# A change to a kernel

A Trainium2 kernel in Tile. Each change is traced through the code before it is run; then its result is given, and at the end why.

## The reference

~~~python
import numpy as np
import jax
import jax.numpy as jnp
def _softmax(x, axis=-1):
    return jax.nn.softmax(x, axis=axis)
def _gelu(x):
    return jax.nn.gelu(x, approximate=True)
def _silu(x):
    return jax.nn.silu(x)
def _sigmoid(x):
    return jax.nn.sigmoid(x)
def _layernorm(x, axis=-1, eps=1e-05):
    m = jnp.mean(x, axis=axis, keepdims=True)
    v = jnp.var(x, axis=axis, keepdims=True)
    return (x - m) / jnp.sqrt(v + eps)
def _scatter_add(tgt, idx, src, axis=0):
    return tgt.at[idx].add(src)
def _segment_sum(src, seg, n):
    return jax.ops.segment_sum(src, seg, n)
kernel_name = 'mk_macaron_d1_jaxref_r4_16e6c2'
def setup_inputs(seed: int=0):
    np.random.seed(seed)
    _w = jnp.asarray
    def _L0_attn_setup():
        import jax, jax.numpy as jnp
        import numpy as np
        B, T, C = (4, 1024, 256)
        H = 16
        LS = 64
        EPS = 1e-06
        def rmsnorm(x, w):
            xf = x.astype(jnp.float32)
            y = xf * jax.lax.rsqrt(jnp.mean(xf * xf, axis=-1, keepdims=True) + EPS)
            return y.astype(x.dtype) * w
        key = jax.random.key(seed)
        k1, k2, k3 = jax.random.split(key, 3)
        x = jax.random.normal(k1, (B, T, C), dtype=jnp.float32)
        w_qkv = jax.random.normal(k2, (C, 3 * C), dtype=jnp.float32) * (1.0 / np.sqrt(C))
        ln_w = jnp.ones((C,), dtype=jnp.float32)
        w_proj = jax.random.normal(k3, (C, C), dtype=jnp.float32) * (1.0 / np.sqrt(C))
        return {'x': x, 'w_qkv': w_qkv, 'ln_w': ln_w, 'w_proj': w_proj}
    _L0_attn_in = _L0_attn_setup()
    def _L0_ffn_setup():
        import jax, jax.numpy as jnp
        import numpy as np
        B, S, H = (4, 512, 256)
        E, K = (8, 2)
        I_R, I_S = (4 * H, 8 * H)
        CAP_FACTOR = 1.25
        SCALE = 1.0
        key = jax.random.key(seed)
        ks = jax.random.split(key, 9)
        std = 0.02
        return {'x': jax.random.normal(ks[0], (B, S, H), jnp.float32), 'router_w': std * jax.random.normal(ks[1], (E, H), jnp.float32), 'rg': std * jax.random.normal(ks[2], (E, H, I_R), jnp.float32), 'ru': std * jax.random.normal(ks[3], (E, H, I_R), jnp.float32), 'rd': std * jax.random.normal(ks[4], (E, I_R, H), jnp.float32), 'sg': std * jax.random.normal(ks[5], (H, I_S), jnp.float32), 'su': std * jax.random.normal(ks[6], (H, I_S), jnp.float32), 'sd': std * jax.random.normal(ks[7], (I_S, H), jnp.float32)}
    _L0_ffn_in = _L0_ffn_setup()
    _d = {'L0_attn_x': _L0_attn_in['x'], 'L0_attn_w_qkv': _L0_attn_in['w_qkv'], 'L0_attn_ln_w': _L0_attn_in['ln_w'], 'L0_attn_w_proj': _L0_attn_in['w_proj'], 'L0_ffn_router_w': _L0_ffn_in['router_w'], 'L0_ffn_rg': _L0_ffn_in['rg'], 'L0_ffn_ru': _L0_ffn_in['ru'], 'L0_ffn_rd': _L0_ffn_in['rd'], 'L0_ffn_sg': _L0_ffn_in['sg'], 'L0_ffn_su': _L0_ffn_in['su'], 'L0_ffn_sd': _L0_ffn_in['sd']}
    _x0 = _d['L0_attn_x']
    _d['L0_attn_x'] = jax.random.normal(jax.random.fold_in(jax.random.key(seed), 1), (2, 2048, 256), dtype=_x0.dtype)
    del _x0
    return _d
def reference(L0_attn_x, L0_attn_w_qkv, L0_attn_ln_w, L0_attn_w_proj, L0_ffn_router_w, L0_ffn_rg, L0_ffn_ru, L0_ffn_rd, L0_ffn_sg, L0_ffn_su, L0_ffn_sd):
    def _L0_attn_ref(x, w_qkv, ln_w, w_proj):
        import jax, jax.numpy as jnp
        import numpy as np
        B, T, C = (4, 1024, 256)
        H = 16
        LS = 64
        EPS = 1e-06
        def rmsnorm(x, w):
            xf = x.astype(jnp.float32)
            y = xf * jax.lax.rsqrt(jnp.mean(xf * xf, axis=-1, keepdims=True) + EPS)
            return y.astype(x.dtype) * w
        Bx, Tx, Cx = x.shape
        ng = Tx // LS
        hd = Cx // H
        xg = x.reshape(Bx, ng, LS, Cx)
        qkv = jnp.einsum('bglc,cd->bgld', xg, w_qkv)
        q, k, v = jnp.split(qkv, 3, axis=-1)
        q = rmsnorm(q, ln_w)
        k = rmsnorm(k, ln_w)
        q = q.reshape(Bx, ng, LS, H, hd).transpose(0, 1, 3, 2, 4)
        k = k.reshape(Bx, ng, LS, H, hd).transpose(0, 1, 3, 2, 4)
        v = v.reshape(Bx, ng, LS, H, hd).transpose(0, 1, 3, 2, 4)
        scale = 1.0 / np.sqrt(hd)
        att = jnp.einsum('bghqd,bghkd->bghqk', q, k) * scale
        causal = jnp.tril(jnp.ones((LS, LS), dtype=bool))
        att = jnp.where(causal, att, -jnp.finfo(att.dtype).max)
        att = jax.nn.softmax(att, axis=-1)
        y = jnp.einsum('bghqk,bghkd->bghqd', att, v)
        y = y.transpose(0, 1, 3, 2, 4).reshape(Bx, Tx, Cx)
        return jnp.einsum('btc,cd->btd', y, w_proj)
    def _L0_ffn_ref(x, router_w, rg, ru, rd, sg, su, sd):
        import jax, jax.numpy as jnp
        import numpy as np
        B, S, H = (4, 512, 256)
        E, K = (8, 2)
        I_R, I_S = (4 * H, 8 * H)
        CAP_FACTOR = 1.25
        SCALE = 1.0
        b, s, h = x.shape
        T = b * s
        capacity = max(int(CAP_FACTOR * T / E), 1)
        xf = x.reshape(T, h)
        eps = jnp.finfo(x.dtype).eps
        xn = xf * jax.lax.rsqrt(jnp.mean(xf * xf, axis=-1, keepdims=True) + eps)
        logits = xn @ router_w.T
        probs = jax.nn.softmax(logits, axis=-1)
        topk_p, topk_i = jax.lax.top_k(probs, K)
        rw = topk_p / jnp.sum(topk_p, axis=-1, keepdims=True)
        one_hot = jax.nn.one_hot(topk_i, E, dtype=x.dtype)
        mask = one_hot.sum(1)
        wdense = (one_hot * rw[..., None]).sum(1)
        sel = mask.T.astype(bool)
        order = jnp.argsort(~sel, axis=1, stable=True)
        dispatch = order[:, :capacity]
        count = sel.sum(axis=1)
        valid = (jnp.arange(capacity)[None, :] < count[:, None]).astype(x.dtype)
        xg = xf[dispatch]
        gate = jax.nn.silu(jnp.einsum('ech,ehi->eci', xg, rg))
        up = jnp.einsum('ech,ehi->eci', xg, ru)
        eout = jnp.einsum('eci,eih->ech', gate * up, rd)
        w = jnp.take_along_axis(wdense.T, dispatch, axis=1)
        contrib = eout * (w * valid)[..., None]
        routed = jnp.zeros_like(xf).at[dispatch.reshape(-1)].add(contrib.reshape(-1, h))
        shared = jax.nn.silu(x @ sg) * (x @ su) @ sd
        return shared + SCALE * routed.reshape(b, s, h)
    x = L0_attn_x
    x = x + 0.5 * _L0_ffn_ref(_layernorm(x, axis=-1), L0_ffn_router_w, L0_ffn_rg, L0_ffn_ru, L0_ffn_rd, L0_ffn_sg, L0_ffn_su, L0_ffn_sd)
    x = x + _L0_attn_ref(_layernorm(x, axis=-1), L0_attn_w_qkv, L0_attn_ln_w, L0_attn_w_proj)
    x = x + 0.5 * _L0_ffn_ref(_layernorm(x, axis=-1), L0_ffn_router_w, L0_ffn_rg, L0_ffn_ru, L0_ffn_rd, L0_ffn_sg, L0_ffn_su, L0_ffn_sd)
    return x
_drawn_inputs = setup_inputs
def setup_inputs(seed=0):
    import zlib
    import numpy as np
    out = dict(_drawn_inputs(seed))
    spreads = {'L0_attn_ln_w': (1.0, 0.2)}
    factors = {'L0_ffn_router_w': 3.758, 'L0_ffn_rg': 3.293, 'L0_ffn_ru': 3.254, 'L0_ffn_rd': 3.248}
    for name, (base, spread) in spreads.items():
        noise = np.random.default_rng([zlib.crc32(name.encode()), seed]).standard_normal(out[name].shape)
        drawn = base * np.exp(spread * noise) if base else spread * noise
        out[name] = jnp.asarray(drawn.astype(out[name].dtype))
    for name, factor in factors.items():
        out[name] = (out[name] * factor).astype(out[name].dtype)
    return out
~~~

## The kernel

This version passes the check below.

~~~python
from contextlib import ExitStack
import concourse.bass as bass
import concourse.tile as tile
from concourse import mybir
from concourse._compat import with_exitstack
from concourse.masks import make_identity
F32 = mybir.dt.float32
F32R = mybir.dt.float32r
F16 = mybir.dt.float16
BF16 = mybir.dt.bfloat16
I32 = mybir.dt.int32
U32 = mybir.dt.uint32
AF = mybir.ActivationFunctionType
ALU = mybir.AluOpType
AX = mybir.AxisListType
PSUM = bass.MemoryType.PSUM
DRAM = bass.MemoryType.DRAM
P = 128
H = 256
T = 4096
NB = 8
BT = 512
E = 8
CAP = 640
IR = 1024
IS = 2048
LN_EPS = 1e-5
RMS_EPS = 1.1920929e-07
SUBS = ((0, 384), (384, 256))
TERMS = ((0, 0), (0, 1), (1, 0))
class Net:
    def __init__(self, ctx, tc, ins):
        self.ctx = ctx
        self.tc = tc
        self.nc = tc.nc
        self.ins = ins
        nc = self.nc
        pool = lambda name, bufs, **k: ctx.enter_context(tc.tile_pool(name=name, bufs=bufs, **k))
        self.cst = pool("cst", 1)
        self.wsh = pool("wsh", 1)
        self.tok = pool("tok", 2)
        self.sm = pool("sm", 2)
        self.dr = pool("dr", 1, space=DRAM)
        self.ps_gu = pool("ps_gu", 3, space=PSUM)
        c = self.cst
        self.ident = c.tile([P, P], F32, name="ident")
        make_identity(nc, self.ident)
        self.tri = c.tile([P, P], BF16, name="tri")
        nc.gpsimd.memset(self.tri, 1.0)
        nc.gpsimd.affine_select(
            out=self.tri, in_=self.tri, pattern=[[1, P]], compare_op=ALU.is_gt,
            fill=0.0, base=0, channel_multiplier=-1)
        self.ones = c.tile([P, P], BF16, name="ones")
        nc.gpsimd.memset(self.ones, 1.0)
        self.iota8 = c.tile([P, E], F32, name="iota8")
        for e in range(E):
            nc.gpsimd.memset(self.iota8[:, e:e + 1], float(e))
        self.mhalf = c.tile([P, 8], F32, name="mhalf")
        nc.gpsimd.memset(self.mhalf, -0.5)
    def phase(self, name, ntok, nout):
        ctx = ExitStack()
        tc = self.tc
        pool = lambda n, bufs, **k: ctx.enter_context(
            tc.tile_pool(name=f"{name}_{n}", bufs=bufs, reuse_waits="tile", **k))
        self.ntok = ntok
        self.xt = pool("xt", 2)
        self.hp = pool("hp", 2)
        self.raw = pool("raw", 2)
        self.at = pool("at", 1)
        self.ps_out = pool("po", nout, space=PSUM)
        self.ps_m = pool("pm", 5 - nout, space=PSUM)
        return ctx
    def split(self, hi, lo, src, eng="act"):
        nc = self.nc
        if eng == "act":
            nc.scalar.copy(hi, src)
        elif eng == "pool":
            nc.gpsimd.tensor_copy(hi, src)
        else:
            nc.vector.tensor_copy(hi, src)
        nc.vector.tensor_tensor(out=lo, in0=src, in1=hi.bitcast(F32), op=ALU.subtract)
    def load_router(self, router_w):
        nc = self.nc
        r = self.raw.tile([E, H], F32, name="rtr", tag="raw")
        nc.sync.dma_start(out=r, in_=router_w)
        self.rwt = self.cst.tile([P, 2, 2, E], F32R, name="rwt")
        p = self.ps_m.tile([P, 2, E], F32, name="prt", tag="m")
        for k in range(2):
            nc.tensor.transpose(p[:, k, :], r[:, k * P:(k + 1) * P], self.ident[:E, :E])
        self.split(self.rwt[:, 0], self.rwt[:, 1], p)
    def load_shared(self, sg, su, sd):
        nc = self.nc
        w = self.wsh
        self.sgu = w.tile([P, 16, 2, 2, 2, P], F32R, name="sgu")
        self.sdw = w.tile([P, 16, 2, H], F32R, name="sdw")
        for c in range(0, 16, 2):
            r = self.raw.tile([P, 2, 2, 2 * P], F32, name=f"rs{c}", tag="raw")
            for i, s in enumerate((sg, su)):
                nc.sync.dma_start(
                    out=r[:, i], in_=s[:, c * P:(c + 2) * P].rearrange("(k p) f -> p k f", p=P))
            for j in range(2):
                src = r[:, :, :, j * P:(j + 1) * P]
                self.split(self.sgu[:, c + j, 0], self.sgu[:, c + j, 1], src)
            r2 = self.raw.tile([P, 2, H], F32, name=f"rd{c}", tag="raw2")
            nc.sync.dma_start(out=r2, in_=sd[c * P:(c + 2) * P].rearrange("(k p) f -> p k f", p=P))
            self.split(self.sdw[:, c:c + 2, 0], self.sdw[:, c:c + 2, 1], r2)
    def layernorm(self, x, X):
        nc = self.nc
        st = self.sm.tile([P, 4, 6], F32, name="st", tag="st")
        mv = self.sm.tile([P, 4, 2], F32, name="mv", tag="mv")
        rstd = self.sm.tile([P, 4], F32, name="rstd", tag="rstd")
        for t in range(4):
            nc.vector.bn_stats(out=st[:, t, :], in_=x[:, t, :])
        for t in range(4):
            nc.vector.bn_aggr(out=mv[:, t, :], in_=st[:, t, :])
        ve = self.sm.tile([P, 4], F32, name="ve", tag="ve")
        nc.vector.tensor_scalar_add(ve, mv[:, :, 1], LN_EPS)
        nc.gpsimd.tensor_tensor(out=rstd, in0=ve, in1=self.mhalf[:, :4], op=ALU.pow)
        for t in range(4):
            nc.vector.tensor_scalar(
                out=X[:, t, :], in0=x[:, t, :], scalar1=mv[:, t, 0:1], scalar2=rstd[:, t:t + 1],
                op0=ALU.subtract, op1=ALU.mult)
        return mv, rstd
    def transpose_split(self, X, hi, lo, nt, off=0):
        nc = self.nc
        for k in range(2):
            p = self.ps_m.tile([P, nt * P], F32, name="ptx", tag="m")
            for t in range(nt):
                nc.tensor.transpose(p[:, t * P:(t + 1) * P], X[:, off + t, k * P:(k + 1) * P], self.ident)
            sl = slice(off * P, (off + nt) * P)
            self.split(hi[:, k, sl], lo[:, k, sl], p)
    def front(self, x):
        X = self.tok.tile([P, 4, H], F32, name="X", tag="X")
        mv, rstd = self.layernorm(x, X)
        hi = self.xt.tile([P, 2, self.ntok], F32R, name="xhi", tag="xhi")
        lo = self.xt.tile([P, 2, self.ntok], F32R, name="xlo", tag="xlo")
        self.transpose_split(X, hi, lo, 4)
        return X, mv, rstd, hi, lo
    def route_init(self, n):
        nc = self.nc
        c = self.cst
        R = {}
        R["gidx"] = c.tile([P, 32, 2], I32, name=f"gidx{n}")
        R["valid"] = c.tile([P, 32, 2], F32, name=f"valid{n}")
        R["dl"] = c.tile([P, 32], F32, name=f"dl{n}")
        R["w"] = c.tile([P, 32, 2], F32, name=f"wt{n}")
        R["run"] = c.tile([P, E], BF16, name=f"run{n}")
        nc.gpsimd.memset(R["run"], 0.0)
        R["xg"] = self.dr.tile([E * CAP, H], F32, name=f"xg{n}")
        R["eo"] = self.dr.tile([E * CAP, H], F32, name=f"eo{n}")
        R["acc"] = self.dr.tile([T, H], F32, name=f"acc{n}")
        return R
    def route(self, R, b, X, mv, rstd, hi, lo):
        nc = self.nc
        sm = self.sm
        js = slice(b * 4, b * 4 + 4)
        pl = self.ps_m.tile([P, 4, E], F32, name="pl", tag="m")
        for t in range(4):
            n = 0
            for k in range(2):
                for (a, w) in TERMS:
                    nc.tensor.matmul(
                        pl[:, t, :], lhsT=(hi, lo)[a][:, k, t * P:(t + 1) * P], rhs=self.rwt[:, w, k, :],
                        start=(n == 0), stop=(n == 5))
                    n += 1
        rs = sm.tile([P, 4], F32, name="rs", tag="rs")
        nc.vector.tensor_tensor(out=rs, in0=rstd, in1=rstd, op=ALU.mult)
        nc.vector.tensor_tensor(out=rs, in0=rs, in1=mv[:, :, 1], op=ALU.mult)
        nc.vector.tensor_scalar_add(rs, rs, RMS_EPS)
        nc.gpsimd.tensor_tensor(out=rs, in0=rs, in1=self.mhalf[:, :4], op=ALU.pow)
        L = sm.tile([P, 4, E], F32, name="L", tag="L")
        nc.vector.tensor_tensor(out=L, in0=pl, in1=rs.unsqueeze(2).to_broadcast([P, 4, E]), op=ALU.mult)
        mx = sm.tile([P, 4, E], F32, name="mx", tag="mx")
        ix = sm.tile([P, 4, E], U32, name="ix", tag="ix")
        for t in range(4):
            nc.vector.max(out=mx[:, t, :], in_=L[:, t, :])
            nc.vector.max_index(out=ix[:, t, :], in_max=mx[:, t, :], in_values=L[:, t, :])
        nc.vector.tensor_tensor(out=R["dl"][:, js], in0=mx[:, :, 1], in1=mx[:, :, 0], op=ALU.subtract)
        ef = sm.tile([P, 4, 2], F32, name="ef", tag="ef")
        nc.vector.tensor_copy(ef, ix[:, :, 0:2])
        oh = sm.tile([P, 4, 2, E], F32, name="oh", tag="oh")
        nc.vector.tensor_tensor(
            out=oh, in0=ef.unsqueeze(3).to_broadcast([P, 4, 2, E]),
            in1=self.iota8.unsqueeze(1).unsqueeze(1).to_broadcast([P, 4, 2, E]), op=ALU.is_equal)
        M = sm.tile([P, 4, E], BF16, name="M", tag="M")
        nc.vector.tensor_tensor(out=M, in0=oh[:, :, 0, :], in1=oh[:, :, 1, :], op=ALU.add)
        C = sm.tile([P, 4, E], BF16, name="C", tag="C")
        nc.vector.tensor_copy(C[:, 0, :], R["run"])
        for t in range(3):
            nc.vector.tensor_tensor(out=C[:, t + 1, :], in0=C[:, t, :], in1=M[:, t, :], op=ALU.add)
        nc.vector.tensor_tensor(out=R["run"], in0=C[:, 3, :], in1=M[:, 3, :], op=ALU.add)
        pp = self.ps_m.tile([P, 4, E], F32, name="pp", tag="m")
        nc.tensor.matmul(pp, lhsT=self.tri, rhs=M, start=True, stop=False)
        nc.tensor.matmul(pp, lhsT=self.ones, rhs=C, start=False, stop=True)
        pk = sm.tile([P, 4, 2, E], F32, name="pk", tag="pk")
        nc.vector.tensor_tensor(
            out=pk, in0=oh, in1=pp.unsqueeze(2).to_broadcast([P, 4, 2, E]), op=ALU.mult)
        pos = sm.tile([P, 4, 2], F32, name="pos", tag="pos")
        nc.vector.tensor_reduce(out=pos, in_=pk, axis=AX.X, op=ALU.add)
        va = R["valid"][:, js, :]
        nc.vector.tensor_scalar(out=va, in0=pos, scalar1=float(CAP), scalar2=None, op0=ALU.is_lt)
        nc.vector.tensor_scalar_min(pos, pos, float(CAP - 1))
        gf = sm.tile([P, 4, 2], F32, name="gf", tag="gf")
        nc.vector.scalar_tensor_tensor(
            out=gf, in0=ef, scalar=float(CAP), in1=pos, op0=ALU.mult, op1=ALU.add)
        nc.vector.tensor_copy(R["gidx"][:, js, :], gf)
        df = sm.tile([P, 4, 2], F32, name="df", tag="df")
        nc.vector.tensor_scalar(out=df, in0=va, scalar1=-8192.0, scalar2=8192.0, op0=ALU.mult, op1=ALU.add)
        nc.vector.tensor_tensor(out=df, in0=df, in1=gf, op=ALU.add)
        di = sm.tile([P, 4, 2], I32, name="di", tag="di")
        nc.vector.tensor_copy(di, df)
        for t in range(4):
            for k in range(2):
                nc.gpsimd.indirect_dma_start(
                    out=R["xg"][:, :],
                    out_offset=bass.IndirectOffsetOnAxis(ap=di[:, t, k:k + 1], axis=0),
                    in_=X[:, t, :], in_offset=None, bounds_check=E * CAP - 1, oob_is_err=False)
    def route_weights(self, R):
        nc = self.nc
        w = R["w"]
        e = self.sm.tile([P, 32], F32, name="we", tag="we")
        s = self.sm.tile([P, 32], F32, name="ws", tag="ws")
        nc.scalar.activation(e, R["dl"], AF.Exp)
        nc.vector.tensor_scalar_add(s, e, 1.0)
        nc.vector.reciprocal(s, s)
        nc.vector.tensor_scalar_mul(s, s, 0.5)
        nc.vector.tensor_copy(w[:, :, 0], s)
        nc.vector.tensor_tensor(out=w[:, :, 1], in0=s, in1=e, op=ALU.mult)
        nc.vector.tensor_tensor(out=w, in0=w, in1=R["valid"], op=ALU.mult)
    def gate_up(self, wc, hi, lo, t0, n, h):
        nc = self.nc
        ps = []
        for i in range(2):
            p = self.ps_gu.tile([P, n], F32, name="pgu", tag="gu")
            j = 0
            for k in range(2):
                for (w, a) in TERMS:
                    nc.tensor.matmul(
                        p, lhsT=wc[:, w, i, k, :], rhs=(hi, lo)[a][:, k, t0:t0 + n],
                        start=(j == 0), stop=(j == 5))
                    j += 1
            ps.append(p)
        s = self.hp.tile([P, BT], F32, name="sl", tag="sl")
        nc.scalar.activation(s[:, :n], ps[0], AF.Silu)
        nc.vector.tensor_tensor(out=s[:, :n], in0=s[:, :n], in1=ps[1], op=ALU.mult)
        self.split(h[0][:, t0:t0 + n], h[1][:, t0:t0 + n], s[:, :n])
    def down(self, outs, nt, h, wd, c, nch):
        nc = self.nc
        for t in range(nt):
            o = outs[t // 2][:, (t % 2) * H:(t % 2 + 1) * H]
            for j, (a, w) in enumerate(TERMS):
                nc.tensor.matmul(
                    o, lhsT=h[a][:, t * P:(t + 1) * P], rhs=wd[:, w, :],
                    start=(c == 0 and j == 0 and t % 2 == 0), stop=(c == nch - 1 and j == 2),
                    skip_group_check=True)
    def hbuf(self):
        hh = self.hp.tile([P, self.ntok], F32R, name="hh", tag="hh")
        hl = self.hp.tile([P, self.ntok], F32R, name="hl", tag="hl")
        return hh, hl
    def shared(self, R, b, x, hi, lo):
        nc = self.nc
        outs = [self.ps_out.tile([P, BT], F32, name="po", tag="po") for _ in range(2)]
        for c in range(16):
            h = self.hbuf()
            self.gate_up(self.sgu[:, c], hi, lo, 0, BT, h)
            self.down(outs, 4, h, self.sdw[:, c], c, 16)
        for i in range(2):
            nc.vector.scalar_tensor_tensor(
                out=x[:, 2 * i:2 * i + 2, :], in0=outs[i].rearrange("p (t f) -> p t f", f=H), scalar=0.5,
                in1=x[:, 2 * i:2 * i + 2, :], op0=ALU.mult, op1=ALU.add)
        nc.sync.dma_start(
            out=R["acc"][b * BT:(b + 1) * BT].rearrange("(t p) f -> p t f", p=P), in_=x)
    def experts(self, R, rg, ru, rd):
        nc = self.nc
        for e in range(E):
            xe = self.raw.tile([P, 5, H], F32, name="xe", tag="xe")
            nc.sync.dma_start(out=xe, in_=R["xg"][e * CAP:(e + 1) * CAP].rearrange("(t p) f -> p t f", p=P))
            hi = self.xt.tile([P, 2, self.ntok], F32R, name="xhi", tag="xhi")
            lo = self.xt.tile([P, 2, self.ntok], F32R, name="xlo", tag="xlo")
            for t0, n in SUBS:
                self.transpose_split(xe, hi, lo, n // P, t0 // P)
            outs = [self.ps_out.tile([P, BT], F32, name="po", tag="po") for _ in range(3)]
            for c in range(8):
                r = self.raw.tile([P, 2, 2, P], F32, name="re", tag="raw")
                for i, s in enumerate((rg, ru)):
                    nc.sync.dma_start(
                        out=r[:, i], in_=s[e, :, c * P:(c + 1) * P].rearrange("(k p) f -> p k f", p=P))
                r2 = self.raw.tile([P, H], F32, name="re2", tag="raw2")
                nc.sync.dma_start(out=r2, in_=rd[e, c * P:(c + 1) * P])
                wc = self.raw.tile([P, 2, 2, 2, P], F32R, name="wc", tag="wc")
                self.split(wc[:, 0], wc[:, 1], r)
                wd = self.raw.tile([P, 2, H], F32R, name="wd", tag="wd")
                self.split(wd[:, 0], wd[:, 1], r2)
                h = self.hbuf()
                for t0, n in SUBS:
                    self.gate_up(wc, hi, lo, t0, n, h)
                self.down(outs, 5, h, wd, c, 8)
            eo = self.raw.tile([P, 5, H], F32, name="eo", tag="xe")
            for i in range(3):
                n = 2 if i < 2 else 1
                nc.vector.tensor_copy(
                    eo[:, 2 * i:2 * i + n, :], outs[i].rearrange("p (t f) -> p t f", f=H)[:, :n, :])
            nc.sync.dma_start(out=R["eo"][e * CAP:(e + 1) * CAP].rearrange("(t p) f -> p t f", p=P), in_=eo)
    def combine(self, R, b):
        nc = self.nc
        y = self.tok.tile([P, 4, H], F32, name="y", tag="x", bufs=3)
        nc.sync.dma_start(out=y, in_=R["acc"][b * BT:(b + 1) * BT].rearrange("(t p) f -> p t f", p=P))
        for t in range(4):
            j = b * 4 + t
            for k in range(2):
                g = self.tok.tile([P, H], F32, name="gk", tag="gk", bufs=2)
                nc.gpsimd.indirect_dma_start(
                    out=g, out_offset=None, in_=R["eo"][:, :],
                    in_offset=bass.IndirectOffsetOnAxis(ap=R["gidx"][:, j, k:k + 1], axis=0))
                nc.vector.scalar_tensor_tensor(
                    out=y[:, t, :], in0=g, scalar=R["w"][:, j, k:k + 1], in1=y[:, t, :],
                    op0=ALU.mult, op1=ALU.add)
        return y
    def attn_init(self, w_qkv, ln_w, w_proj):
        nc = self.nc
        a = self.at
        self.wqkv = a.tile([P, 2, 2, 3 * H], F32R, name="wqkv")
        self.wpr = a.tile([P, 2, 2, H], F32R, name="wpr")
        for k in range(2):
            for c0, n in ((0, 2 * H), (2 * H, H)):
                r = a.tile([P, 2 * H], F32, name="rq", tag="q32")[:, :n]
                nc.sync.dma_start(out=r, in_=w_qkv[k * P:(k + 1) * P, c0:c0 + n])
                self.split(self.wqkv[:, 0, k, c0:c0 + n], self.wqkv[:, 1, k, c0:c0 + n], r)
        wp = w_proj.rearrange("(j r c) f -> r j c f", r=2, c=16)
        for k in range(2):
            r = a.tile([P, H], F32, name="rp", tag="yy")
            for j in range(8):
                nc.sync.dma_start(out=r[j * 16:(j + 1) * 16], in_=wp[k, j])
            self.split(self.wpr[:, 0, k], self.wpr[:, 1, k], r)
        self.lnw = a.tile([P, 2, H], F32, name="lnw")
        nc.sync.dma_start(out=self.lnw[:, 1, :], in_=ln_w.unsqueeze(0).to_broadcast([P, H]))
        nc.vector.tensor_scalar_mul(self.lnw[:, 0, :], self.lnw[:, 1, :], 0.25)
        self.id16 = a.tile([P, P], F16, name="id16")
        nc.vector.tensor_copy(self.id16, self.ident)
        self.mask = a.tile([P, 64], F32, name="mask")
        m2 = a.tile([P, 64], F32, name="m2")
        for m, base in ((self.mask, 0), (m2, -64)):
            nc.gpsimd.memset(m, 0.0)
            nc.gpsimd.affine_select(
                out=m, in_=m, pattern=[[-1, 64]], compare_op=ALU.is_ge, fill=-3.0e38,
                base=base, channel_multiplier=1)
        nc.vector.tensor_copy(self.mask[64:P], m2[64:P])
        self.QT = []
        self.V2 = []
        for i in range(1):
            q = a.tile([P, 8, 2, 2, 64], F16, name=f"QT{i}")
            nc.gpsimd.memset(q, 0.0)
            self.QT.append(q)
        for i in range(2):
            v = a.tile([P, 2, 2, 8, 34], F16, name=f"V2{i}")
            nc.gpsimd.memset(v[:, :, 0, :, 32:33], 1.0)
            nc.gpsimd.memset(v[:, :, 1, :, 32:33], 0.0)
            self.V2.append(v)
        self.ati = 0
    def attn_qkv(self, X, t):
        nc = self.nc
        a = self.at
        QT = self.QT[0]
        V2 = self.V2[self.ati % 2]
        self.ati += 1
        hi = a.tile([P, 2, P], F32R, name="axh")
        lo = a.tile([P, 2, P], F32R, name="axl")
        p = self.ps_m.tile([P, 2, P], F32, name="pta", tag="m")
        for k in range(2):
            nc.tensor.transpose(p[:, k, :], X[:, t, k * P:(k + 1) * P], self.ident)
        self.split(hi, lo, p)
        pqk = self.ps_m.tile([P, 2, H], F32, name="pqk", tag="m")
        pv = self.ps_m.tile([P, H], F32, name="pv", tag="m")
        for ps, c0, n in ((pqk.rearrange("p a b -> p (a b)"), 0, 2 * H), (pv, 2 * H, H)):
            i = 0
            for k in range(2):
                for (x, w) in TERMS:
                    nc.tensor.matmul(
                        ps, lhsT=(hi, lo)[x][:, k, :], rhs=self.wqkv[:, w, k, c0:c0 + n],
                        start=(i == 0), stop=(i == 5))
                    i += 1
        ss = self.sm.tile([P, 2], F32, name="ss")
        qk = a.tile([P, 2, H], F32, name="qk", tag="q32")
        for i in range(2):
            nc.scalar.activation(qk[:, i, :], pqk[:, i, :], AF.Square, accum_out=ss[:, i:i + 1])
        nc.vector.tensor_scalar(
            out=ss, in0=ss, scalar1=1.0 / H, scalar2=1e-6, op0=ALU.mult, op1=ALU.add)
        nc.gpsimd.tensor_tensor(out=ss, in0=ss, in1=self.mhalf[:, :2], op=ALU.pow)
        qp = []
        for i in range(2):
            nc.vector.scalar_tensor_tensor(
                out=qk[:, i, :], in0=pqk[:, i, :], scalar=ss[:, i:i + 1], in1=self.lnw[:, i, :],
                op0=ALU.mult, op1=ALU.mult)
            s = a.tile([P, 16, 4, 16], F16, name=f"qs{i}")
            src = qk[:, i, :].rearrange("p (h c) -> p h c", c=16).unsqueeze(2).to_broadcast([P, 16, 2, 16])
            hsel, lsel = (s[:, :, 0:2, :], s[:, :, 2:4, :]) if i == 0 else (s[:, :, 0::2, :], s[:, :, 1::2, :])
            nc.scalar.copy(hsel, src)
            nc.vector.tensor_tensor(out=lsel, in0=src, in1=hsel, op=ALU.subtract)
            qp.append(s.rearrange("p (j r) a c -> p j (r a c)", r=2))
        KT = a.tile([P, 8, P], F16, name="KT")
        for i in range(2):
            p = self.ps_m.tile([P, 8, P], F16, name="pT", tag="m")
            for j in range(8):
                nc.tensor.transpose(p[:, j, :], qp[i][:, j, :], self.id16)
            if i == 0:
                for r in range(2):
                    (nc.scalar.copy if r == 0 else nc.vector.tensor_copy)(
                        QT[r * 64:(r + 1) * 64, :, :, r, :],
                        p[r * 64:(r + 1) * 64].rearrange("p j (g q) -> p j g q", q=64))
            else:
                nc.vector.tensor_copy(KT, p)
        vs = a.tile([P, 2, H], F16, name="vs")
        nc.scalar.copy(vs[:, 0, :], pv)
        nc.vector.tensor_tensor(out=vs[:, 1, :], in0=pv, in1=vs[:, 0, :], op=ALU.subtract)
        for g in range(2):
            for d in range(2):
                nc.vector.tensor_copy(
                    V2[d * 64:(d + 1) * 64, g, :, :, 0:32],
                    vs[g * 64:(g + 1) * 64].rearrange("p l (j c) -> p l j c", c=32))
        return QT, KT, V2
    def attn_scores(self, QT, KT, S):
        nc = self.nc
        for g in range(2):
            p = self.ps_m.tile([P, 8, 64], F32, name="psc", tag="m")
            for j in range(8):
                nc.tensor.matmul(
                    p[:, j, :], lhsT=QT[:, j, g].rearrange("p r q -> p (r q)"),
                    rhs=KT[:, j, g * 64:(g + 1) * 64], start=True, stop=True)
            nc.vector.tensor_tensor(
                out=S[:, g * 8:(g + 1) * 8, :], in0=p,
                in1=self.mask.unsqueeze(1).to_broadcast([P, 8, 64]), op=ALU.add)
        mx = self.sm.tile([P, 16], F32, name="amx")
        nc.vector.tensor_reduce(out=mx, in_=S, axis=AX.X, op=ALU.max)
        nc.gpsimd.tensor_tensor(
            out=S, in0=S, in1=mx.unsqueeze(2).to_broadcast([P, 16, 64]), op=ALU.subtract)
    def attn_out(self, S, V2, y, t):
        nc = self.nc
        a = self.at
        e16 = a.tile([P, 16, 2, 64], F16, name="e16")
        nc.scalar.copy(e16[:, :, 0, :], S)
        nc.vector.tensor_tensor(out=e16[:, :, 1, :], in0=S, in1=e16[:, :, 0, :], op=ALU.subtract)
        Y = a.tile([P, 2, 8, 16], F32, name="Y", tag="yy")
        for g in range(2):
            p = self.ps_m.tile([P, 8, P], F16, name="pE", tag="m")
            for j in range(8):
                nc.tensor.transpose(
                    p[:, j, :], e16[:, g * 8 + j].rearrange("p l k -> p (l k)"), self.id16)
            ET = a.tile([P, 8, P], F16, name="ET")
            (nc.vector.tensor_copy if g == 0 else nc.scalar.copy)(ET, p)
            py = self.ps_m.tile([P, 8, 33], F32, name="py", tag="m")
            for j in range(8):
                for l in range(2):
                    nc.tensor.matmul(
                        py[:, j, :], lhsT=ET[:, j, :], rhs=V2[:, g, l, j, 0:33], start=(l == 0), stop=(l == 1))
            rc = self.sm.tile([P, 8], F32, name="rc")
            nc.vector.reciprocal(rc, py[:, :, 32])
            for r in range(2):
                sl = slice(r * 64, (r + 1) * 64)
                nc.vector.tensor_tensor(
                    out=Y[sl, g], in0=py[sl, :, r * 16:(r + 1) * 16],
                    in1=rc[sl].unsqueeze(2).to_broadcast([64, 8, 16]), op=ALU.mult)
        p = self.ps_m.tile([P, 2, 2, 64], F32, name="pyt", tag="m")
        for g in range(2):
            nc.tensor.transpose(
                p[:, g].rearrange("p r q -> p (r q)"), Y[:, g].rearrange("p j c -> p (j c)"), self.ident)
        yt = [a.tile([P, 2, 2, 64], F32R, name=f"yt{i}") for i in range(2)]
        self.split(yt[0], yt[1], p.rearrange("p g r q -> p r g q"))
        po = self.ps_m.tile([P, H], F32, name="pao", tag="m")
        i = 0
        for r in range(2):
            for (x, w) in TERMS:
                nc.tensor.matmul(
                    po, lhsT=yt[x][:, r].rearrange("p g q -> p (g q)"), rhs=self.wpr[:, w, r, :],
                    start=(i == 0), stop=(i == 5))
                i += 1
        nc.vector.tensor_tensor(out=y[:, t, :], in0=po, in1=y[:, t, :], op=ALU.add)
    def attention(self, y):
        nc = self.nc
        X = self.tok.tile([P, 4, H], F32, name="X", tag="X")
        self.layernorm(y, X)
        for t in range(0, 4, 2):
            S = self.at.tile([P, 2, 16, 64], F32, name="S")
            vs = []
            for u in range(2):
                QT, KT, V2 = self.attn_qkv(X, t + u)
                self.attn_scores(QT, KT, S[:, u])
                vs.append(V2)
            nc.scalar.activation(S, S, AF.Exp)
            for u in range(2):
                self.attn_out(S[:, u], vs[u], y, t + u)
def view(d, b):
    return d[b * BT:(b + 1) * BT].rearrange("(t p) f -> p t f", p=P)
@with_exitstack
def macaron(ctx, tc, x, w_qkv, ln_w, w_proj, router_w, rg, ru, rd, sg, su, sd, out):
    nc = tc.nc
    x = x.rearrange("b s h -> (b s) h")
    out = out.rearrange("b s h -> (b s) h")
    n = Net(ctx, tc, None)
    n.nqt = 2
    R1 = n.route_init(0)
    R2 = n.route_init(1)
    x2 = n.dr.tile([T, H], F32, name="x2")
    def load(src, b):
        xb = n.tok.tile([P, 4, H], F32, name="x", tag="x", bufs=3)
        nc.sync.dma_start(out=xb, in_=view(src, b))
        return xb
    def shared(R, src, b):
        xb = load(src, b)
        X, mv, rstd, hi, lo = n.front(xb)
        n.shared(R, b, xb, hi, lo)
    def route(R, src, b, xb=None):
        if xb is None:
            xb = load(src, b)
        X, mv, rstd, hi, lo = n.front(xb)
        n.route(R, b, X, mv, rstd, hi, lo)
        return xb, hi, lo
    with n.phase("a", BT, 2):
        zt = n.raw.tile([P, H], F32, name="zero")
        nc.gpsimd.memset(zt, 0.0)
        for R in (R1, R2):
            for e in range(2):
                nc.sync.dma_start(
                    out=R["xg"][e * 4 * CAP:(e + 1) * 4 * CAP].rearrange("(t p) f -> p t f", p=P),
                    in_=zt.unsqueeze(1).to_broadcast([P, 20, H]))
        n.load_router(router_w)
        n.load_shared(sg, su, sd)
        for b in range(6):
            if b < 5:
                xb, hi, lo = route(R1, x, b)
                n.shared(R1, b, xb, hi, lo)
            else:
                shared(R1, x, b)
            if b == 4:
                for b2 in (5, 6, 7):
                    route(R1, x, b2)
        n.route_weights(R1)
    with n.phase("b", CAP, 3):
        n.experts(R1, rg, ru, rd)
    with n.phase("c", BT, 2):
        n.attn_init(w_qkv, ln_w, w_proj)
        def att(b):
            y = n.combine(R1, b)
            n.attention(y)
            nc.sync.dma_start(out=view(x2, b), in_=y)
            route(R2, x2, b, y)
        order = [("a", 0), ("a", 1), ("s1", 6), ("a", 2), ("s1", 7), ("a", 3), ("s2", 0), ("a", 4), ("s2", 1),
                 ("a", 5), ("s2", 2), ("a", 6), ("s2", 3), ("a", 7), ("s2", 4)]
        for k, b in order:
            if k == "a":
                att(b)
            elif k == "s1":
                shared(R1, x, b)
            else:
                shared(R2, x2, b)
        n.route_weights(R2)
    with n.phase("d", CAP, 3):
        n.experts(R2, rg, ru, rd)
    with n.phase("e", BT, 2):
        for b in range(5, 8):
            shared(R2, x2, b)
        for b in range(NB):
            y = n.combine(R2, b)
            nc.sync.dma_start(out=view(out, b), in_=y)
_INS = ['L0_attn_x', 'L0_attn_w_qkv', 'L0_attn_ln_w', 'L0_attn_w_proj', 'L0_ffn_router_w', 'L0_ffn_rg',
        'L0_ffn_ru', 'L0_ffn_rd', 'L0_ffn_sg', 'L0_ffn_su', 'L0_ffn_sd']
_OUTS = [((2, 2048, 256), 'float32')]
def kernel(**inputs):
    import numpy as _np
    import concourse.bacc as _bacc
    import concourse.tile as _tile
    from concourse import mybir as _mybir
    from concourse.bass_utils import run_bass_kernel_spmd as _run
    nc = _bacc.Bacc("TRN2", target_bir_lowering=False, num_devices=1)
    arrays, args = {}, []
    for name in _INS:
        a = _np.ascontiguousarray(inputs[name])
        arrays[f"in_{name}_dram"] = a
        args.append(nc.dram_tensor(f"in_{name}_dram", a.shape, _mybir.dt.from_np(a.dtype), kind="ExternalInput").ap())
    for i, (shape, dtype) in enumerate(_OUTS):
        dt = _mybir.dt.from_np(_np.dtype(dtype))
        args.append(nc.dram_tensor(f"out_{i}_dram", shape, dt, kind="ExternalOutput").ap())
    with _tile.TileContext(nc) as tc:
        macaron(tc, *args)
    r = _run(nc, [arrays], core_ids=[0])
    got = tuple(r.results[0][f"out_{i}_dram"] for i in range(len(_OUTS)))
    return got[0]
~~~

## The check

Each version is built for the chip and then run in the instruction-level simulator with its race detector on. The run must end, and the outputs must be finite and agree with the reference within bounds. A version can fail by a data race, a semaphore race, a deadlock, NaN or inf, wrong values, a read of memory that it has not written, or a refusal by the build. The simulator fills memory that was never written with NaN and refuses most reads of bytes that still belong to an earlier tile. Tile gives a tile its slot at its first write; tiles of one tag take their slots in the order in which the code first writes them, while other ready work may be reordered; a deadlock over slots is found when the kernel is built.

## Change 1, to the kernel above

~~~diff
--- before.py
+++ after.py
@@ -69,6 +69,8 @@
         self.at = pool("at", 1)
         self.ps_out = pool("po", nout, space=PSUM)
         self.ps_m = pool("pm", 5 - nout, space=PSUM)
+        self.pend = None
+        ctx.callback(lambda: self.defer(None))
         return ctx
     def split(self, hi, lo, src, eng="act"):
         nc = self.nc
@@ -253,6 +255,10 @@
                     o, lhsT=h[a][:, t * P:(t + 1) * P], rhs=wd[:, w, :],
                     start=(c == 0 and j == 0 and t % 2 == 0), stop=(c == nch - 1 and j == 2),
                     skip_group_check=True)
+    def defer(self, f):
+        p, self.pend = self.pend, f
+        if p is not None:
+            p()
     def hbuf(self):
         hh = self.hp.tile([P, self.ntok], F32R, name="hh", tag="hh")
         hl = self.hp.tile([P, self.ntok], F32R, name="hl", tag="hl")
@@ -263,13 +269,17 @@
         for c in range(16):
             h = self.hbuf()
             self.gate_up(self.sgu[:, c], hi, lo, 0, BT, h)
-            self.down(outs, 4, h, self.sdw[:, c], c, 16)
-        for i in range(2):
-            nc.vector.scalar_tensor_tensor(
-                out=x[:, 2 * i:2 * i + 2, :], in0=outs[i].rearrange("p (t f) -> p t f", f=H), scalar=0.5,
-                in1=x[:, 2 * i:2 * i + 2, :], op0=ALU.mult, op1=ALU.add)
-        nc.sync.dma_start(
-            out=R["acc"][b * BT:(b + 1) * BT].rearrange("(t p) f -> p t f", p=P), in_=x)
+            def fin(c=c, h=h):
+                self.down(outs, 4, h, self.sdw[:, c], c, 16)
+                if c < 15:
+                    return
+                for i in range(2):
+                    nc.vector.scalar_tensor_tensor(
+                        out=x[:, 2 * i:2 * i + 2, :], in0=outs[i].rearrange("p (t f) -> p t f", f=H), scalar=0.5,
+                        in1=x[:, 2 * i:2 * i + 2, :], op0=ALU.mult, op1=ALU.add)
+                nc.sync.dma_start(
+                    out=R["acc"][b * BT:(b + 1) * BT].rearrange("(t p) f -> p t f", p=P), in_=x)
+            self.defer(fin)
     def experts(self, R, rg, ru, rd):
         nc = self.nc
         for e in range(E):
@@ -294,13 +304,18 @@
                 h = self.hbuf()
                 for t0, n in SUBS:
                     self.gate_up(wc, hi, lo, t0, n, h)
-                self.down(outs, 5, h, wd, c, 8)
-            eo = self.raw.tile([P, 5, H], F32, name="eo", tag="xe")
-            for i in range(3):
-                n = 2 if i < 2 else 1
-                nc.vector.tensor_copy(
-                    eo[:, 2 * i:2 * i + n, :], outs[i].rearrange("p (t f) -> p t f", f=H)[:, :n, :])
-            nc.sync.dma_start(out=R["eo"][e * CAP:(e + 1) * CAP].rearrange("(t p) f -> p t f", p=P), in_=eo)
+                def fin(e=e, c=c, h=h, wd=wd, outs=outs):
+                    self.down(outs, 5, h, wd, c, 8)
+                    if c < 7:
+                        return
+                    eo = self.raw.tile([P, 5, H], F32, name="eo", tag="xe")
+                    for i in range(3):
+                        n = 2 if i < 2 else 1
+                        nc.vector.tensor_copy(
+                            eo[:, 2 * i:2 * i + n, :], outs[i].rearrange("p (t f) -> p t f", f=H)[:, :n, :])
+                    nc.sync.dma_start(
+                        out=R["eo"][e * CAP:(e + 1) * CAP].rearrange("(t p) f -> p t f", p=P), in_=eo)
+                self.defer(fin)
     def combine(self, R, b):
         nc = self.nc
         y = self.tok.tile([P, 4, H], F32, name="y", tag="x", bufs=3)
@@ -558,6 +573,7 @@
     with n.phase("e", BT, 2):
         for b in range(5, 8):
             shared(R2, x2, b)
+        n.defer(None)
         for b in range(NB):
             y = n.combine(R2, b)
             nc.sync.dma_start(out=view(out, b), in_=y)
~~~

### Trace

1. Hunks, in order.
   - `phase`: sets `self.pend = None` and registers `ctx.callback(lambda: self.defer(None))` after every pool is entered.
   - New `defer(f)`: swaps `self.pend` for `f` and calls the previous closure.
   - `shared`: `down`, the `scalar_tensor_tensor` into `x` and the store to `R["acc"]` move into `fin(c=c, h=h)`. Touched: `po` PSUM tiles, tags `hh`/`hl`, tag `x`.
   - `experts`: `down`, the `eo` copies and the store to `R["eo"]` move into `fin(e, c, h, wd, outs)`. Touched: tags `hh`/`hl`, `wd`, `po`, and `xe` (shared by `xe` and `eo`).
   - Phase e: `n.defer(None)` before the combine loop.

2. Closure capture. In `shared`, `c` and `h` change per trip and are bound as defaults; `outs`, `x`, `b` and `R` belong to one call and are never rebound in it. In `experts`, `e`, `c`, `h`, `wd` and `outs` change and all five are defaults; `R` and `nc` do not. Inside `fin`, `self.raw` is looked up at call time, so the moment of the flush matters (step 3).

3. Could the last closure run after its pools close, or in the next phase's pools? An `ExitStack` unwinds last-in first-out. The callback is registered after `self.ps_m = pool(...)`, so at exit it runs before any pool exits. `self.raw` and `self.ps_out` are still this phase's, because the next `n.phase(...)` call comes only after the `with` block ends. `defer(None)` leaves `self.pend` as None, so `self.pend = None` in the next phase drops nothing. Closed by the placement of `ctx.callback`.

4. `shared` by hand. c=0: `gate_up(0)` writes h0, `defer(fin0)` calls whatever was pending. c=1: `gate_up(1)` writes h1, then `fin0` emits `down(0)`. c=7: h7 written, then `down(6)`. c=15: h15 written, then `down(14)`. `fin15` waits for the next `defer`. All 16 downs are emitted once and in order, so the first matmul on each `po` tile is still c=0, t even, j=0 with `start` true.
   - Bits: the Trainium skill's PSUM page says `first_mm` clears the bits of the whole 2 KiB bank over the written quadrants. A `po` tile is 512 fp32, one bank. t=0 starts it and t=1 then overwrites its clear columns; no `gate_up` matmul between them touches that bank, since `pgu` comes from pool `ps_gu`. Accumulation is unchanged.

5. `hh`/`hl` with two slots each: is a third tile needed at once? When h(c+1) is written, h(c) is unread. h(c+2) is first written in `gate_up(c+2)`, after `down(c)` was emitted at the end of trip c+1. At most two are live: h0, h1; then h2 reuses h0's slot after `down(0)`. Across blocks h15 and the next block's h0 are the pair, and `fin15` comes before the next h1. Closed.

6. `po` slots. In `shared` two tiles with two slots; the next block's `outs` get a slot at their first write, in its `fin0`. That runs at c=1, while the prior `fin15`, containing the reads of the old `outs`, runs at c=0. The new writes wait on reads earlier in the code. In `experts` three tiles over three slots, and `fin7` of e precedes `fin0` of e+1 in the same way. No cycle.

7. `wd`, two slots: wd(c) is read in `fin(c)`, emitted after `gate_up(c+1)`. wd(c+1) fills the second slot; wd(c+2) is written after `down(c)` was emitted. Across experts, wd7 and the next wd0 are the pair. `wc` is read only in its own trip. Closed.

8. Tag `xe`, two slots, new write order: xe0, xe1, eo0, xe2, eo1, ..., xe7, eo6, eo7. xe0 is finished after its transposes. xe1 takes the other slot; eo0 takes xe0's. xe2 waits for xe1's transposes, which wait on nothing later. eo1 waits for the store of eo0 or the transposes of xe2. eo7 comes at phase exit after eo6. Every wait points to work that does not need the waiting tile. The copies write `eo` 0:2, 2:4, 4:5, all five blocks before the store, and `outs[2]` is read only in its first 256 columns, those t=4 wrote.

9. Tag `x`, three slots, is the tight one, because `fin15` keeps x until the next shared call. Phase a, b=4: after `n.shared`, x4 awaits its `fin15`. Then `for b2 in (5, 6, 7): route(R1, x, b2)` writes x5, x6 and x7, and `shared(R1, x, 5)` writes another, all before `fin15` of b=4 in the code. Four tiles over three slots: deadlock?
   - x5 and x6 in these routes are read only by `layernorm` (`bn_stats` and `tensor_scalar`), so their slots come free at once; x7 can take one of them.
   - Should x7 instead be held to x4's slot, it waits on `fin15` of b=4. That closure needs h15 (already written), `self.sdw`, the already placed `outs`, x4 and the DRAM `acc`. It allocates no tile and reads nothing from x5..x7 or from the next `gate_up`, so it is ready work that may run ahead of the blocked load.
   No cycle either way.

10. Phase c, tag `x`: order a0, a1, s1 6, a2, s1 7, a3, s2 0, and so on. After s1 6, x6 is pending; a2 takes a `y`, s1 7 takes x7, then x6 is released. That is three at most. a3's `y` and s2 0's tile join x7 likewise. `attention` allocates from `at`, `sm`, `tok` tag `X` and `ps_m`, none held by a closure. The pending `outs` occupy only `ps_out` banks.

11. DRAM readers of the moved stores: is any read placed before its write in the code, where it would get old or NaN bytes?
   - `acc` of R1, blocks 0..4: flushed by the following shared call. Block 5: flushed at the exit of phase a. Block 6: flushed in s1 7 at c=0; its read is `combine(R1, 6)` in a6, much later. Block 7: flushed in s2 0; read in a7.
   - `acc` of R2: 0..3 flushed by the next shared calls, 4 at phase c exit, 5 and 6 by the following calls in phase e, 7 by `n.defer(None)` right before the combine loop. `combine(R2, 0)` starts after that line.
   - `eo`: experts 0..6 flushed in the next expert, 7 at the exit of b or d, before `combine` in c or e.
   All writes precede their reads, so the dependencies run the same way as before.

12. x itself: `fin15` adds `outs` into x4 after `front` read it; `route` also ran earlier and scatters from `X`, a separate tile. In phase c the `att` tiles `y` are never given to `shared`. The values are as before.

13. Operands and space: no instruction is new in kind and no pool, tag or size grows. Vector reads PSUM with one PSUM input (`outs[i]`; `in1` is SBUF), in line with the PSUM page.

14. Weighing: the riskiest access is the delayed use of x4 while phase a loads x5..x7; it closes because `fin15` needs no slot and depends on none of those loads, and because x5 and x6 are released after `layernorm`. Next is the final `acc` block, closed by `n.defer(None)`. No fault was found; the remaining doubt is how the scheduler treats the four `x` tiles. The forecast is a pass.

Verdict before the run: it passes the check (chance of passing: 86 in 100).

### Result

The version passed the check.

## Why change 1 passed

A near version produced NaN or inf:

~~~text
NonfiniteError: acc1_110 has 131072 nan elements, 100%
~~~

From that version to this one:

~~~diff
--- before.py
+++ after.py
@@ -574,4 +574,5 @@
         for b in range(5, 8):
             shared(R2, x2, b)
+        n.defer(None)
         for b in range(NB):
             y = n.combine(R2, b)
~~~

`defer` holds the last block's `fin` until the next `defer` call. That `fin` contains the down matmuls for c=15, the add into `x` and the store to `R["acc"]`. The place most easily broken is phase e. After `shared(R2, x2, 7)` no further shared call follows, and `combine(R2, 7)` loads that same slice of `acc1`. The line `n.defer(None)` between the two loops traces the store before any combine load, so the load depends on the store.

The near version lacks only that line. There the closure ran at the `ctx.callback` on phase exit, after all eight combines had been traced. The load of block 7 therefore preceded its producer in the code and could not depend on it. The message fits: `acc1_110` names `acc1`, the `acc` of R2, and 131072 = 512 x 256 is exactly one block, all of it NaN, as never-written DRAM reads in the simulator. It prints no block index, but blocks 5 and 6 were flushed by the following shared calls, which leaves block 7.

The rule, that Tile tracks dependencies in the order in which the code issues accesses, comes from the Tile description and the code. The other flushes hold too: phases a, b, c and d end with the callback before a later phase reads `acc` or `eo`.

On a chip. No chip run of this version is shown, and a pass in the simulator leaves that open.

The trace in hindsight. Step 11 decided it: it lists each deferred store against its reader and puts block 7 of R2 on `n.defer(None)`. Step 14 ranked the `x` slots above this line, though the near run shows this line to be necessary.

Step 9 is false in "Four tiles over three slots": x4 plus loads of x5, x6, x7 and the second block 5 make five, and step 14 repeats it as "the four `x` tiles". The conclusion stands, since the routed tiles free early.

The pass settles the doubt about a build deadlock on tag `x` with x4 held. It does not show which slot x7 took; that part of step 9 leaned on the scheduler's choice.

To carry over. When a kernel defers its last write into a closure, list every reader of the slice it writes and check that a flush stands before the first of these reads in code order. A flush at scope exit does not cover readers inside the same scope.
